# Filter layer of the edge phase: packed edge attributes and a block-diagonal weight table, one matmul per quad

A Trainium2 kernel in raw Bass, reviewed for correctness before it was run.

## The reference

~~~python
import numpy as np
import jax
import jax.numpy as jnp
def _softmax(x, axis=-1):
    return jax.nn.softmax(x, axis=axis)
def _gelu(x):
    return jax.nn.gelu(x, approximate=True)
def _silu(x):
    return jax.nn.silu(x)
def _sigmoid(x):
    return jax.nn.sigmoid(x)
def _layernorm(x, axis=-1, eps=1e-05):
    m = jnp.mean(x, axis=axis, keepdims=True)
    v = jnp.var(x, axis=axis, keepdims=True)
    return (x - m) / jnp.sqrt(v + eps)
def _scatter_add(tgt, idx, src, axis=0):
    return tgt.at[idx].add(src)
def _segment_sum(src, seg, n):
    return jax.ops.segment_sum(src, seg, n)
kernel_name = 'mk_gnn_resnorm_d1_gnn_r8_51b17e'
def setup_inputs(seed: int=0):
    np.random.seed(seed)
    _w = jnp.asarray
    def _rec_inputs():
        import jax
        import jax.numpy as jnp
        _gk = jax.random.key(seed)
        x = -8.776e-05 + 1 * jax.random.normal(jax.random.fold_in(_gk, 1), (12500, 128), jnp.float32)
        src = jax.random.randint(jax.random.fold_in(_gk, 2), (400000,), 0, 12500, jnp.int32)
        dst = jnp.minimum((12500 * jax.random.uniform(jax.random.fold_in(_gk, 3), (400000,)) ** 2.0).astype(jnp.int32), 99999)
        _o = jnp.argsort(dst, stable=True)
        src = src[_o]
        dst = dst[_o]
        edge_attr_20 = jax.random.uniform(jax.random.fold_in(_gk, 12), (400000, 20), jnp.float32, 0.0, 1)
        edge_weight = jax.random.uniform(jax.random.fold_in(_gk, 13), (400000,), jnp.float32, 0.0, 0.999998)
        return (x, src, dst, edge_attr_20, edge_weight)
    x, src, dst, edge_attr_20, edge_weight = _rec_inputs()
    def _L0_gnn_setup():
        import jax, jax.numpy as jnp
        import numpy as np
        import math
        LOG2 = math.log(2.0)
        def shifted_softplus(x):
            return jax.nn.softplus(x) - LOG2
        key = jax.random.key(seed)
        ks = jax.random.split(key, 12)
        n_atoms, n_pairs = (5000, 80000)
        d_basis, d_filt, n_rbf = (128, 128, 20)
        x = jax.random.normal(ks[0], (n_atoms, d_basis), dtype=jnp.float32)
        f_ij = jax.random.uniform(ks[1], (n_pairs, n_rbf), dtype=jnp.float32)
        idx_i = jax.random.randint(ks[2], (n_pairs,), 0, n_atoms)
        idx_j = jax.random.randint(ks[3], (n_pairs,), 0, n_atoms)
        rcut_ij = jax.random.uniform(ks[4], (n_pairs,), dtype=jnp.float32)
        s_in = 1.0 / math.sqrt(d_basis)
        s_f = 1.0 / math.sqrt(n_rbf)
        s_out = 1.0 / math.sqrt(d_filt)
        W_in = jax.random.uniform(ks[5], (d_filt, d_basis), minval=-s_in, maxval=s_in)
        b_in = jax.random.uniform(ks[6], (d_filt,), minval=-s_in, maxval=s_in)
        W_f = jax.random.uniform(ks[7], (d_filt, n_rbf), minval=-s_f, maxval=s_f)
        b_f = jax.random.uniform(ks[8], (d_filt,), minval=-s_f, maxval=s_f)
        W_out = jax.random.uniform(ks[9], (d_basis, d_filt), minval=-s_out, maxval=s_out)
        b_out = jax.random.uniform(ks[10], (d_basis,), minval=-s_out, maxval=s_out)
        return {'x': x, 'f_ij': f_ij, 'idx_i': idx_i, 'idx_j': idx_j, 'rcut_ij': rcut_ij, 'W_in': W_in, 'b_in': b_in, 'W_f': W_f, 'b_f': b_f, 'W_out': W_out, 'b_out': b_out}
    _L0_gnn_all = _L0_gnn_setup()
    _L0_gnn_in = {k: v for k, v in _L0_gnn_all.items() if k in ('W_in', 'b_in', 'W_f', 'b_f', 'W_out', 'b_out')}
    del _L0_gnn_all
    return {'x': x, 'src': src, 'dst': dst, 'edge_attr_20': edge_attr_20, 'edge_weight': edge_weight, 'L0_gnn_W_in': _L0_gnn_in['W_in'], 'L0_gnn_b_in': _L0_gnn_in['b_in'], 'L0_gnn_W_f': _L0_gnn_in['W_f'], 'L0_gnn_b_f': _L0_gnn_in['b_f'], 'L0_gnn_W_out': _L0_gnn_in['W_out'], 'L0_gnn_b_out': _L0_gnn_in['b_out']}
def reference(x, src, dst, edge_attr_20, edge_weight, L0_gnn_W_in, L0_gnn_b_in, L0_gnn_W_f, L0_gnn_b_f, L0_gnn_W_out, L0_gnn_b_out):
    import jax
    import jax.numpy as jnp
    def _L0_gnn_ref(x, f_ij, idx_i, idx_j, rcut_ij, W_in, b_in, W_f, b_f, W_out, b_out):
        import jax, jax.numpy as jnp
        import numpy as np
        import math
        LOG2 = math.log(2.0)
        def shifted_softplus(x):
            return jax.nn.softplus(x) - LOG2
        n_atoms = x.shape[0]
        h = x @ W_in.T + b_in
        Wij = shifted_softplus(f_ij @ W_f.T + b_f) * rcut_ij[:, None]
        x_ij = h[idx_j] * Wij
        agg = jax.ops.segment_sum(x_ij, idx_i, num_segments=n_atoms)
        return shifted_softplus(agg @ W_out.T + b_out)
    x = _layernorm(x + _L0_gnn_ref(x, edge_attr_20, src, dst, edge_weight, L0_gnn_W_in, L0_gnn_b_in, L0_gnn_W_f, L0_gnn_b_f, L0_gnn_W_out, L0_gnn_b_out), axis=-1)
    return x
_drawn_inputs = setup_inputs
def setup_inputs(seed=0):
    import zlib
    import numpy as np
    out = dict(_drawn_inputs(seed))
    spreads = {}
    factors = {}
    for name, (base, spread) in spreads.items():
        noise = np.random.default_rng([zlib.crc32(name.encode()), seed]).standard_normal(out[name].shape)
        drawn = base * np.exp(spread * noise) if base else spread * noise
        out[name] = jnp.asarray(drawn.astype(out[name].dtype))
    for name, factor in factors.items():
        out[name] = (out[name] * factor).astype(out[name].dtype)
    return out
~~~

## The kernel before

This version passed the check below.

Parts that the change does not touch are left out, as marked.

~~~python
from contextlib import ExitStack
import concourse.bass as bass
from concourse import mybir
ALU = mybir.AluOpType
ACT = mybir.ActivationFunctionType
AX_X = mybir.AxisListType.X
F32 = mybir.dt.float32
BF16 = mybir.dt.bfloat16
I32 = mybir.dt.int32
P = 128
QUAD = 4
QE = QUAD * P
GROUP = 2
GT = GROUP * QUAD
GE = GROUP * QE
REPLICAS = QUAD
EPS = 1e-5
C_SRC, C_WEIGHT, C_DUMMY, C_NODE = 0, GT, 2 * GT, 3 * GT
COLS = 3 * GT + 1
CREDIT = 4
HS = 5
def after(k):
    return k + CREDIT + 1
def quad_of(i, j):
    return i * (2 * GROUP) + j
def group_of(i, j):
    return i * 2 + j // GROUP
def prepare(nc, t):
    A_, S = t["dram"], t["sbuf"]
    cols_all, dst_all, ident, tri = S["cols_all"], S["dst_all"], S["ident"], S["tri"]
    nodes_pad, tiles, groups = t["nodes_pad"], t["tiles"], t["groups"]
    blocks = -(-groups // P)
    hi_mask = (-(-t["nodes"] // P) * P - 1)
    hi_mask = (1 << hi_mask.bit_length()) - P
    nq = nodes_pad // QE
    passes = nq // HS
    assert nq % HS == 0 and hi_mask < (1 << 15)
    with ExitStack() as ctx:
        def sb(name, shape, dt):
            return ctx.enter_context(nc.sbuf_tensor(f"{name}_sb", shape, dt))
        def sem(name):
            return ctx.enter_context(nc.semaphore(f"{name}_sem"))
        nat = sb("nat", [P, 2, tiles], I32)
        hi_int = sb("hi_int", [P, tiles], I32)
        hi_row = sb("hi_row", [P, 2, tiles], BF16)
        lo_row = sb("lo_row", [P, 2, tiles], BF16)
        src_col = sb("src_col", [P, tiles], I32)
        w_col = sb("w_col", [P, tiles], F32)
        dst_g = sb("dst_g", [P, blocks, GE], I32)
        least = sb("least", [P, blocks], F32)
        most = sb("most", [P, blocks], F32)
        span = sb("span", [P, blocks], F32)
        wide = sb("wide", [P, blocks], F32)
        wide_any = sb("wide_any", [P, 1], F32)
        base_int = sb("base_int", [P, blocks], I32)
        base_bc = sb("base_bc", [P, groups], I32)
        part_i = sb("part_i", [P, 1], I32)
        part = sb("part", [P, 1], F32)
# ... lines 59 to 61 left out
        zeros = sb("zeros", [P, nodes_pad // 8], F32)
        xT = sb("xT", [P, HS, QE], F32)
        h_sb = sb("h_sb", [P, HS, QE], F32)
        w_in = sb("w_in", [P, P], F32)
        b_in = sb("b_in", [P, P], F32)
        h_ps = ctx.enter_context(nc.psum_tensor("h_ps", [P, HS, QE], F32))
        flag_ps = ctx.enter_context(nc.psum_tensor("flag_ps", [P, QE], F32))
        dstg_in, nat_in, dnat_in = sem("dstg_in"), sem("nat_in"), sem("dnat_in")
        col_in, w_in_sem, wts_in, tab_in = sem("col_in"), sem("w_in_sem"), sem("wts_in"), sem("tab_in")
        xT_in = [sem(f"xT_in{s}") for s in range(HS)]
        h_out = [sem(f"h_out{s}") for s in range(HS)]
        rows_out, base_out, base_in, basebc_in = (sem("rows_out"), sem("base_out"), sem("base_in"),
                                                  sem("basebc_in"))
        zeroed, zeros_set, part_set, dummy_set = sem("zeroed"), sem("zeros_set"), sem("part_set"), sem("dummy_set")
        consts_set, lims_set, lims_done, span_done = (sem("consts_set"), sem("lims_set"), sem("lims_done"),
                                                      sem("span_done"))
        base_done, flag_mm, flag_done, hi_masked = sem("base_done"), sem("flag_mm"), sem("flag_done"), sem("hi_masked")
        hi_done, lo_done, cols_set, h_mm, h_done = (sem("hi_done"), sem("lo_done"), sem("cols_set"), sem("h_mm"),
                                                    sem("h_done"))
        iota_done, attr_ones, sel_zero, sel_set = (sem("iota_done"), sem("attr_ones"), sem("sel_zero"),
                                                   sem("sel_set"))
        masks_base, masks_done, weights_set = sem("masks_base"), sem("masks_done"), sem("weights_set")
        block = ctx.enter_context(nc.Block())
        @block.sync
        def _(sp):
            for b in range(blocks):
                n = min(P, groups - b * P)
                sp.dma_start(dst_g[0:n, b, :], A_["dst_g"][b * P:b * P + n]).then_inc(dstg_in, 16)
            sp.dma_start(w_in[:], A_["w_inT"]).then_inc(wts_in, 16)
            sp.dma_start(b_in[:], A_["b_in"]).then_inc(wts_in, 16)
            sp.dma_start(nat[:, 0, :], A_["src_nat"]).then_inc(nat_in, 16)
            sp.dma_start(nat[:, 1, :], A_["dst_nat"]).then_inc(dnat_in, 16)
            sp.dma_start(src_col[:], A_["src_col"]).then_inc(col_in, 16)
            sp.dma_start(w_col[:], A_["w_col"]).then_inc(w_in_sem, 16)
            sp.dma_start(dst_all[:], A_["dst_col"]).then_inc(tab_in, 16)
            sp.dma_start(S["w_f"][:], A_["w_fT"]).then_inc(tab_in, 16)
            sp.dma_start(S["w_out"][:], A_["w_outT"]).then_inc(tab_in, 16)
            sp.dma_start(S["b_out"][:], A_["b_out"]).then_inc(tab_in, 16)
            def load_x(i, s, again):
                if again:
                    sp.wait_ge(h_mm, i * HS + (s + 1 - HS))
                sp.dma_start(xT[:, s, :], A_["xT"][:, bass.ds(i * (HS * QE) + s * QE, QE)]).then_inc(xT_in[s], 16)
            for s in range(HS):
                load_x(0, s, False)
            sp.wait_ge(base_done, 1)
            for b in range(blocks):
                n = min(P, groups - b * P)
                sp.dma_start(A_["bases"][b * P:b * P + n], base_int[0:n, b:b + 1]).then_inc(base_out, 16)
            with sp.Fori(1, passes) as i:
                for s in range(HS):
                    load_x(i, s, True)
            sp.wait_ge(base_out, 16 * blocks)
            bases_row = A_["bases"].rearrange("g a -> a g")
            sp.dma_start(S["base_row"][:], bases_row[:, 0:groups]).then_inc(base_in, 16)
            sp.dma_start(base_bc[:], bases_row[:, 0:groups].broadcast_to([P, groups])).then_inc(basebc_in, 16)
            sp.wait_ge(hi_done, 2)
            sp.wait_ge(lo_done, 2)
            for a in range(2):
                for r, half in ((2 * a, hi_row), (2 * a + 1, lo_row)):
                    sp.dma_start(A_["rows"][r].rearrange("(p c) -> p c", p=P), half[:, a, :]).then_inc(rows_out, 16)
            sp.wait_ge(rows_out, 64)
            sp.wait_ge(base_in, 16)
            sp.wait_ge(tab_in, 64)
        @block.gpsimd
        def _(pool):
            nc.gpsimd.memset(zeros[:], 0.0).then_inc(zeros_set, 1)
            nc.gpsimd.iota(part_i[:], pattern=[[0, 1]], base=0, channel_multiplier=1).then_inc(iota_done, 1)
            nc.gpsimd.memset(ones_sq[:], 1.0).then_inc(masks_base, 1)
            pool.wait_ge(zeros_set, 1)
            step = nodes_pad // 8
            for q in range(8):
                for r in range(REPLICAS):
                    flat = A_["agg"][r].rearrange("(p a) f -> p (a f)", p=P)
                    n = nodes_pad // 8
                    pool.dma_start(flat[:, q * n:(q + 1) * n], zeros[:]).then_inc(zeroed, 16)
            pool.wait_ge(masks_base, 1)
            nc.gpsimd.affine_select(out=tri[:], in_=ones_sq[:], compare_op=ALU.is_ge, fill=0.0, base=0,
                                    pattern=[[-1, P]], channel_multiplier=1).then_inc(masks_done, 1)
# ... lines 140 to 142 left out
            nc.gpsimd.tensor_copy(cols_all[:, :, C_WEIGHT:C_WEIGHT + GT],
                                  w_col[:].rearrange("p (g t) -> p g t", t=GT)).then_inc(weights_set, 1)
            pool.wait_ge(weights_set, 1)
            pool.wait_ge(masks_done, 2)
            pool.wait_ge(zeroed, 16 * 8 * REPLICAS)
        @block.scalar
        def _(act):
            def store_h(i, s):
                act.wait_ge(h_done, i * HS + (s + 1))
                rows = A_["h"][bass.ds(i * (HS * QE) + s * QE, QE)].rearrange("(p t) f -> p (t f)", t=QUAD)
                act.dma_start(rows, h_sb[:, s, :]).then_inc(h_out[s], 16)
            with act.Fori(0, passes) as i:
# ... lines 155 to 159 left out
            for s in range(HS):
                act.wait_ge(h_out[s], 16 * passes)
        @block.tensor
        def _(pe):
            pe.wait_ge(wts_in, 32)
            def products(i, s, again):
                pe.wait_ge(xT_in[s], i * 16 + 16)
                if again:
                    pe.wait_ge(h_done, i * HS + (s + 1 - HS))
                x_s = xT[:, s, :].rearrange("k (p t) -> k p t", t=QUAD)
                for q in range(QUAD):
                    mm = nc.tensor.matmul(h_ps[:, s, q * P:(q + 1) * P], x_s[:, :, q], w_in[:], start=True, stop=True)
                mm.then_inc(h_mm, 1)
            for s in range(HS):
                products(0, s, False)
            with pe.Fori(1, passes) as i:
                for s in range(HS):
                    products(i, s, True)
            pe.wait_ge(span_done, 3)
            nc.tensor.matmul(flag_ps[0:1, 0:1], wide_any[:], ones_col[:], start=True, stop=True).then_inc(flag_mm, 1)
        @block.vector
        def _(dve):
            nc.vector.memset(least[:], 0.0).then_inc(lims_set, 1)
            nc.vector.memset(most[:], 0.0).then_inc(lims_set, 1)
            nc.vector.memset(ones_col[:], 1.0)
            nc.vector.memset(S["ones_row"][:], 1.0)
            nc.vector.memset(S["half"][:], 0.5)
            nc.vector.memset(S["minus_half"][:], -0.5)
            nc.vector.memset(S["attr"][:], 1.0)
            nc.vector.memset(S["sel_src"][:], 0.0).then_inc(sel_zero, 1)
            nc.vector.memset(S["sel_dst"][:], 1.0).then_inc(sel_zero, 1)
            dve.wait_ge(sel_zero, 2)
            nc.vector.memset(S["sel_src"][0:2, :], 1.0)
            nc.vector.memset(S["sel_dst"][0:2, :], 0.0).then_inc(sel_set, 1)
            dve.wait_ge(dstg_in, 16 * blocks)
            dve.wait_ge(lims_set, 2)
            for b in range(blocks):
                n = min(P, groups - b * P)
                nc.vector.tensor_reduce(least[0:n, b:b + 1], dst_g[0:n, b, :], AX_X, ALU.min).then_inc(lims_done, 1)
                nc.vector.tensor_reduce(most[0:n, b:b + 1], dst_g[0:n, b, :], AX_X, ALU.max).then_inc(lims_done, 1)
            dve.wait_ge(lims_done, 2 * blocks)
            nc.vector.tensor_copy(base_int[:], least[:]).then_inc(base_done, 1)
            nc.vector.tensor_tensor(span[:], most[:], least[:], ALU.subtract).then_inc(span_done, 1)
            dve.wait_ge(span_done, 1)
            nc.vector.tensor_scalar(wide[:], span[:], float(P - 1), None, ALU.is_gt).then_inc(span_done, 1)
            dve.wait_ge(span_done, 2)
            nc.vector.tensor_reduce(wide_any[:], wide[:], AX_X, ALU.add).then_inc(span_done, 1)
            def split(a, arrived):
                dve.wait_ge(arrived, 16)
                if a:
                    dve.wait_ge(hi_done, a)
                nc.vector.tensor_scalar(hi_int[:], nat[:, a, :], hi_mask, None, ALU.bitwise_and).then_inc(hi_masked, 1)
                dve.wait_ge(hi_masked, a + 1)
                nc.vector.tensor_tensor(lo_row[:, a, :], nat[:, a, :], hi_int[:], ALU.subtract).then_inc(lo_done, 1)
            def add_bias(i, s, again):
# ... lines 215 to 217 left out
                nc.vector.tensor_tensor(h_sb[:, s, :].rearrange("p (t f) -> p t f", t=QUAD),
                                        h_ps[:, s, :].rearrange("p (t f) -> p t f", t=QUAD),
                                        b_in[:].rearrange("p (a f) -> p a f", a=1).broadcast_to([P, QUAD, P]),
                                        ALU.add).then_inc(h_done, 1)
            dve.wait_ge(wts_in, 32)
            for s in range(HS):
                add_bias(0, s, False)
            with dve.Fori(1, passes) as i:
                for s in range(HS):
                    add_bias(i, s, True)
            split(0, nat_in)
            dve.wait_ge(iota_done, 1)
            nc.vector.tensor_copy(part[:], part_i[:]).then_inc(part_set, 1)
            dve.wait_ge(part_set, 1)
            nc.vector.tensor_scalar(dummy[:], part[:], float(t["nodes"]), None, ALU.add).then_inc(dummy_set, 1)
            dve.wait_ge(col_in, 16)
            nc.vector.tensor_copy(cols_all[:, :, C_SRC:C_SRC + GT],
                                  src_col[:].rearrange("p (g t) -> p g t", t=GT)).then_inc(cols_set, 1)
            dve.wait_ge(dummy_set, 1)
            nc.vector.tensor_scalar(cols_all[:, :, C_DUMMY:C_DUMMY + GT],
                                    src_col[:].rearrange("p (g t) -> p g t", t=GT), -1.0, dummy[:, 0:1],
                                    ALU.mult, ALU.add).then_inc(cols_set, 1)
            split(1, dnat_in)
            dve.wait_ge(flag_mm, 1)
            nc.vector.tensor_copy(S["flag"][:], flag_ps[0:1, 0:1]).then_inc(flag_done, 1)
            dve.wait_ge(basebc_in, 16)
            nc.vector.tensor_scalar(cols_all[:, :, C_NODE], base_bc[:], part[:, 0:1], None,
                                    ALU.add).then_inc(cols_set, 1)
            dve.wait_ge(cols_set, 3)
            dve.wait_ge(flag_done, 1)
            dve.wait_ge(sel_set, 1)
def edges(nc, t):
    A_, S = t["dram"], t["sbuf"]
    cols_all, dst_all, ident, tri = S["cols_all"], S["dst_all"], S["ident"], S["tri"]
    groups = t["groups"]
    quads = groups * GROUP
    passes = (groups - 1) // 2
    rest = quads - 4 * passes
    with ExitStack() as ctx:
        def sb(name, shape, dt):
            return ctx.enter_context(nc.sbuf_tensor(f"{name}_sb", shape, dt))
        def psum(name, shape):
            return ctx.enter_context(nc.psum_tensor(name, shape, F32))
        def sem(name):
            return ctx.enter_context(nc.semaphore(f"{name}_sem"))
        attr = S["attr"]
        KA = attr.shape[0]
        rows = sb("rows", [4, 2, GE], BF16)
        window = sb("window", [P, 2, P], F32)
        cols = sb("cols", [P, 2, COLS], F32)
# ... lines 268 to 281 left out
        dst_ps = psum("dst_ps", [P, QE])
        filt_ps = psum("filt_ps", [P, 2, QE])
        gath_ps = psum("gath_ps", [P, 2, QE])
        sum_ps = psum("sum_ps", [P, 2, QE])
        loads_in = [sem(f"loads_in{s}") for s in range(2)]
        gathered = [sem(f"gathered{s}") for s in range(2)]
        scattered = [sem(f"scattered{r}") for r in range(REPLICAS)]
# ... lines 289 to 304 left out
        def both_ways(eng, body):
            wide = eng.value_load(S["flag"][0:1, 0:1], min_val=0, max_val=groups)
            with eng.If(wide == 0):
                body(True)
            with eng.Else():
                body(False)
        def steps(eng, step, local, head=()):
            for j in head:
                step(0, j, local)
            with eng.Fori(0, passes) as i:
                for j in range(4):
                    step(i, j, local)
            for j in range(rest):
                step(passes, j, local, last=True)
        def beyond(j, last):
            return last and j >= rest
        @block.sync
        def _(sp):
            def load(i, g, local):
                s = g % 2
                group = i * 2 + g
                sp.wait_ge(linear_done, after((group - 2) * GROUP + 1))
                sp.wait_ge(spread_done, after((group - 2) * GROUP + 1))
                sp.dma_start(attr[0:KA - 1, s, :], A_["attrT"][:, bass.ds(group * GE, GE)]).then_inc(loads_in[s], 16)
                sp.dma_start(rows[:, s, :], A_["rows"][:, bass.ds(group * GE, GE)]).then_inc(loads_in[s], 16)
                if local:
                    sp.wait_ge(gather_done, after((group - 2) * GROUP + 1))
                    base = sp.value_load(S["base_row"][0:1, bass.ds(group, 1)], min_val=0, max_val=t["nodes"] - 1)
                    sp.dma_start(window[:, s, :], A_["h"][bass.ds(base, P)]).then_inc(loads_in[s], 16)
            def body(local):
                with sp.Fori(0, passes) as i:
                    for g in range(2):
                        load(i, g, local)
                for g in range(rest // GROUP):
                    load(passes, g, local)
            both_ways(sp, body)
        def loads(local):
            return 48 if local else 32
        @block.tensor
        def _(pe):
            for s in (spread_done, gather_done, linear_done, sum_done):
                pe.sem_inc(s, CREDIT)
            def arrived(i, j, local):
                pe.wait_ge(loads_in[(j // GROUP) % 2], (i + (j // GROUP) // 2 + 1) * loads(local))
            def spread(i, j, local):
                k, g, e = quad_of(i, j), (j // GROUP) % 2, (j % GROUP) * QE
                arrived(i, j, local)
                pe.wait_ge(merge_done, after(k - 1))
                nc.tensor.matmul(src_ps[:], S["sel_src"][:], rows[:, g, e:e + QE], start=True, stop=True)
                if local:
                    pe.wait_ge(onehot_done, after(k - 1))
                mm = nc.tensor.matmul(dst_ps[:], S["sel_dst"][:], rows[:, g, e:e + QE], start=True, stop=True)
                mm.then_inc(spread_done, 1)
            def linear(i, j, local):
                k, g, e = quad_of(i, j), (j // GROUP) % 2, (j % GROUP) * QE
                arrived(i, j, local)
                pe.wait_ge(filt_done, after(k - 2))
                for q in range(QUAD):
                    mm = nc.tensor.matmul(filt_ps[:, j % 2, q * P:(q + 1) * P], attr[:, g, e + q * P:e + (q + 1) * P],
                                          S["w_f"][:], start=True, stop=True)
                mm.then_inc(linear_done, 1)
            def gather(i, j, local):
                k, g = quad_of(i, j), (j // GROUP) % 2
                pe.wait_ge(onehot_done, after(k))
                pe.wait_ge(msg_done, after(k - 2))
                for q in range(QUAD):
                    mm = nc.tensor.matmul(gath_ps[:, j % 2, q * P:(q + 1) * P], onehot[:, j % 2, q * P:(q + 1) * P],
                                          window[:, g, :], start=True, stop=True)
                mm.then_inc(gather_done, 1)
            def merge_sources(i, j):
                k = quad_of(i, j)
                pe.wait_ge(merge_done, after(k))
                pe.wait_ge(msg_done, after(k))
                pe.wait_ge(stage_done, after(k - 2))
                for q in range(QUAD):
                    sl = slice(q * P, (q + 1) * P)
                    mm = nc.tensor.matmul(sum_ps[:, j % 2, sl], merge[:, j % 2, sl], msg[:, j % 2, sl],
                                          start=True, stop=True)
                mm.then_inc(sum_done, 1)
            def step(i, j, local, last=False):
                if local and not beyond(j + 1, last):
# ... lines 386 to 397 left out
        def _(dve):
            for s in (onehot_done, merge_done, target_done, filt_done, msg_done, moved_done, cols_done):
                dve.sem_inc(s, CREDIT)
            def begin(i, j, local):
                k, s, g, c = quad_of(i, j), j % 2, (j // GROUP) % 2, (j % GROUP) * QUAD
                group = group_of(i, j)
                if j % GROUP == 0:
                    dve.wait_ge(msg_done, after(k - 3))
                    if not local:
                        nc.vector.tensor_copy(dst_i[:, g, :], dst_all[:, bass.ds(group * GT, GT)])
                    nc.vector.tensor_copy(cols[:, g, :], cols_all[:, bass.ds(group, 1), :].rearrange("p a c -> p (a c)")
                                          ).then_inc(cols_done, 1)
                dve.wait_ge(cols_done, after(group))
                dve.wait_ge(spread_done, after(k))
                if local:
                    dve.wait_ge(gather_done, after(k - 2))
                    nc.vector.tensor_scalar(onehot[:, s, :], dst_ps[:], cols[:, g, C_NODE:C_NODE + 1], None,
                                            ALU.is_equal).then_inc(onehot_done, 1)
                dve.wait_ge(sum_done, after(k - 2))
                for q in range(QUAD):
                    sl = slice(q * P, (q + 1) * P)
                    ins = nc.vector.scalar_tensor_tensor(out=merge[:, s, sl], in0=src_ps[:, sl],
                                                         scalar=cols[:, g, C_SRC + c + q:C_SRC + c + q + 1],
                                                         in1=tri[:], op0=ALU.is_equal, op1=ALU.mult,
                                                         accum_out=count[:, s, q:q + 1])
                ins.then_inc(merge_done, 1)
            def targets_a(i, j):
                k, s, g, c = quad_of(i, j), j % 2, (j // GROUP) % 2, (j % GROUP) * QUAD
                dve.wait_ge(merge_done, after(k))
                nc.vector.scalar_tensor_tensor(out=moved[:, s, :], in0=count[:, s, :], scalar=1.5,
                                               in1=cols[:, g, C_DUMMY + c:C_DUMMY + c + QUAD],
                                               op0=ALU.is_gt, op1=ALU.mult).then_inc(moved_done, 1)
            def targets_b(i, j):
                k, s, g, c = quad_of(i, j), j % 2, (j // GROUP) % 2, (j % GROUP) * QUAD
                dve.wait_ge(moved_done, after(k))
                dve.wait_ge(landed, after(k - 4) * QUAD)
                nc.vector.tensor_tensor(target[:, j % 4, :], moved[:, s, :], cols[:, g, C_SRC + c:C_SRC + c + QUAD],
                                        ALU.add).then_inc(target_done, 1)
            def softplus(i, j):
                k, s = quad_of(i, j), j % 2
                dve.wait_ge(log_done, after(k))
                dve.wait_ge(msg_done, after(k - 1))
                nc.vector.scalar_tensor_tensor(out=filt[:], in0=filt_ps[:, s, :], scalar=0.0, in1=logp[:, s, :],
                                               op0=ALU.max, op1=ALU.add).then_inc(filt_done, 1)
            def messages(i, j, local):
                k, s, g, c = quad_of(i, j), j % 2, (j // GROUP) % 2, (j % GROUP) * QUAD
                dve.wait_ge(filt_done, after(k))
                if local:
# ... lines 446 to 450 left out
                for q in range(QUAD):
                    sl = slice(q * P, (q + 1) * P)
                    ins = nc.vector.scalar_tensor_tensor(out=msg[:, s, sl], in0=filt[:, sl],
                                                         scalar=cols[:, g, C_WEIGHT + c + q:C_WEIGHT + c + q + 1],
                                                         in1=rows_of_h[:, s, sl], op0=ALU.mult, op1=ALU.mult)
                ins.then_inc(msg_done, 1)
            def step(i, j, local, last=False):
# ... lines 458 to 470 left out
        def _(act):
            for s in (size_done, exp_done, log_done, stage_done):
                act.sem_inc(s, CREDIT)
            def chain(i, j):
                k, s = quad_of(i, j), j % 2
                act.wait_ge(linear_done, after(k))
                act.wait_ge(exp_done, after(k - 2))
                nc.scalar.activation(size[:, s, :], filt_ps[:, s, :], ACT.Abs).then_inc(size_done, 1)
                act.wait_ge(size_done, after(k))
                act.wait_ge(log_done, after(k - 2))
# ... lines 481 to 498 left out
        def _(pool):
            pool.sem_inc(landed, CREDIT * QUAD)
            def gather_rows(i, j):
# ... lines 502 to 505 left out
                for q in range(QUAD):
                    nc.gpsimd.indirect_dma_start(
                        gath[:, s, q * P:(q + 1) * P], None, A_["h"],
                        bass.IndirectOffsetOnAxis(ap=dst_i[:, g, c + q:c + q + 1], axis=0)).then_inc(gathered[s], 16)
            def add(i, j, first):
                k = quad_of(i, j)
                pool.wait_ge(target_done, after(k))
                pool.wait_ge(stage_done, after(k))
                for q in range(QUAD):
# ... lines 515 to 517 left out
                    nc.gpsimd.indirect_dma_start(
                        A_["agg"][q], bass.IndirectOffsetOnAxis(ap=target[:, j % 4, q:q + 1], axis=0),
                        stage[:, j % 4, q * P:(q + 1) * P], None, compute_op=ALU.add).then_inc(scattered[q], 16)
            def step(i, j, local, last=False, first=False):
                if not local and not beyond(j + 1, last):
# ... lines 523 to 537 left out
def finish(nc, t):
    A_, S = t["dram"], t["sbuf"]
# ... lines 540 to 546 left out
    NIN = REPLICAS + 1
    with ExitStack() as ctx:
        def sb(name, shape, dt=F32):
            return ctx.enter_context(nc.sbuf_tensor(f"{name}_sb", shape, dt))
        def psum(name, shape):
            return ctx.enter_context(nc.psum_tensor(name, shape, F32))
        def sem(name):
            return ctx.enter_context(nc.semaphore(f"{name}_sem"))
# ... lines 555 to 606 left out
        def _(pool):
# ... lines 608 to 624 left out
            steps(pool, step)
        @block.tensor
        def _(pe):
            for s in (turned, linear_done):
                pe.sem_inc(s, CREDIT)
            def turn(i, j):
                k, s = quad_of(i, j), j % 2
                pe.wait_ge(pair_a_done, after(k))
                pe.wait_ge(pair_b_done, after(k))
                pe.wait_ge(turned_sb, after(k - 2))
                for q in range(QUAD):
                    sl = slice(q * P, (q + 1) * P)
                    nc.tensor.matmul(aggT_ps[:, s, sl], pair_a[:, s, sl], ident[:], start=True, stop=False)
                    mm = nc.tensor.matmul(aggT_ps[:, s, sl], pair_b[:, s, sl], ident[:], start=False, stop=True)
                mm.then_inc(turned, 1)
            def linear(i, j):
                k, s = quad_of(i, j), j % 2
                pe.wait_ge(turned_sb, after(k))
                pe.wait_ge(soft_done, after(k - 2))
                for q in range(QUAD):
                    sl = slice(q * P, (q + 1) * P)
                    nc.tensor.matmul(out_ps[:, s, sl], aggT[:, s, sl], S["w_out"][:], start=True, stop=False)
                    mm = nc.tensor.matmul(out_ps[:, s, sl], S["ones_row"][:], S["b_out"][:], start=False, stop=True)
                mm.then_inc(linear_done, 1)
            def step(i, j, last=False):
                if not beyond(j + 1, last):
# ... lines 651 to 655 left out
        def _(act):
# ... lines 657 to 659 left out
            def copy_turned(i, j):
                k, s = quad_of(i, j), j % 2
                act.wait_ge(turned, after(k))
                act.wait_ge(linear_done, after(k - 2))
                nc.scalar.copy(aggT[:, s, :], aggT_ps[:, s, :]).then_inc(turned_sb, 1)
            def chain(i, j):
                k, s = quad_of(i, j), j % 2
                act.wait_ge(linear_done, after(k))
                act.wait_ge(exp_done, after(k - 2))
# ... lines 669 to 676 left out
            def store(i, j, last=False):
                k, s = quad_of(i, j), j % 4
                n = tail // QUAD if last and j == rest - 1 else P
                act.wait_ge(norm_done, after(k))
                act.dma_start(A_["out"][bass.ds(k * QE, n * QUAD)].rearrange("(p t) f -> p (t f)", t=QUAD),
                              normed[0:n, s, :]).then_inc(stored[s], 16)
            def step(i, j, last=False):
# ... lines 684 to 692 left out
        def _(dve):
            for s in (pair_a_done, soft_done, res_done, stats_done, moments_done, varep_done, norm_done):
                dve.sem_inc(s, CREDIT)
            def add_pair(i, j):
                k, s = quad_of(i, j), j % 4
                dve.wait_ge(parts_in[s], (i + j // 4 + 1) * (16 * NIN))
                dve.wait_ge(turned, after(k - 2))
                nc.vector.tensor_tensor(pair_a[:, j % 2, :], part_sum[:, s, 0, :], part_sum[:, s, 1, :],
                                        ALU.add).then_inc(pair_a_done, 1)
            def normalise(i, j, again, add_next):
                k, s = quad_of(i, j), j % 2
                dve.wait_ge(log_done, after(k))
                dve.wait_ge(res_done, after(k - 1))
# ... lines 706 to 720 left out
                dve.wait_ge(moments_done, after(k))
                nc.vector.tensor_scalar(varep[:, s, :], moments[:, s, :, 1], EPS, None, ALU.add).then_inc(varep_done, 1)
                dve.wait_ge(rstd_done, after(k))
                if again:
                    dve.wait_ge(stored[j % 4], (i + j // 4) * 16)
                for q in range(QUAD):
                    sl = slice(q * P, (q + 1) * P)
                    ins = nc.vector.tensor_scalar(normed[:, j % 4, sl], res[:, sl], moments[:, s, q, 0:1],
                                                  rstd[:, s, q:q + 1], ALU.subtract, ALU.mult)
                ins.then_inc(norm_done, 1)
            def step(i, j, last=False, again=True):
                normalise(i, j, again, add_next=not beyond(j + 2, last))
            add_pair(0, 0)
            add_pair(0, 1)
            for j in range(4):
                step(0, j, again=False)
            with dve.Fori(1, passes) as i:
                for j in range(4):
                    step(i, j)
            for j in range(rest):
                step(passes, j, last=True)
def schnet_block(nc, xT, x, dst_g, src_nat, dst_nat, src_col, dst_col, w_col, attrT, w_inT, b_in, w_fT, w_outT,
                 b_out, out):
    nodes = x.shape[0]
    groups = dst_g.shape[0]
    edges_pad = groups * GE
    nodes_pad = xT.shape[1]
    KA = w_fT.shape[0]
    assert nodes_pad >= nodes + P
    with ExitStack() as ctx:
        def sb(name, shape, dt=F32):
            return ctx.enter_context(nc.sbuf_tensor(f"{name}_sb", shape, dt))
        dram = dict(xT=xT, x=x, dst_g=dst_g, src_nat=src_nat, dst_nat=dst_nat, src_col=src_col, dst_col=dst_col,
                    w_col=w_col, attrT=attrT, w_inT=w_inT, b_in=b_in, w_fT=w_fT, w_outT=w_outT, b_out=b_out, out=out)
        dram["h"] = nc.dram_tensor("h", (nodes_pad, P), F32, kind="Internal").ap()
        dram["rows"] = nc.dram_tensor("index_rows", (4, edges_pad), BF16, kind="Internal").ap()
        dram["bases"] = nc.dram_tensor("bases", (-(-groups // P) * P, 1), I32, kind="Internal").ap()
        dram["agg"] = [nc.dram_tensor(f"agg{r}", (nodes_pad, P), F32, kind="Internal").ap() for r in range(REPLICAS)]
        sbuf = dict(
            cols_all=sb("cols_all", [P, groups, COLS]),
            dst_all=sb("dst_all", [P, groups * GT], I32),
            attr=sb("attr", [KA, 2, GE]),
            ident=sb("ident", [P, P]),
            tri=sb("tri", [P, P]),
            w_f=sb("w_f", [KA, P]),
            w_out=sb("w_out", [P, P]),
            b_out=sb("b_out", [1, P]),
            ones_row=sb("ones_row", [1, P]),
            half=sb("half", [P, 1]),
            minus_half=sb("minus_half", [P, QUAD]),
            sel_src=sb("sel_src", [4, P], BF16),
            sel_dst=sb("sel_dst", [4, P], BF16),
            base_row=sb("base_row", [1, groups], I32),
            flag=sb("flag", [1, 1], I32),
        )
        t = dict(dram=dram, sbuf=sbuf, nodes=nodes, nodes_pad=nodes_pad, groups=groups, tiles=groups * GT)
        prepare(nc, t)
        edges(nc, t)
        finish(nc, t)
def layouts(x, src, dst, edge_attr_20, edge_weight, L0_gnn_W_in, L0_gnn_b_in, L0_gnn_W_f, L0_gnn_b_f, L0_gnn_W_out,
            L0_gnn_b_out):
    import numpy as np
    nodes, E = x.shape[0], src.shape[0]
    groups = -(-E // GE)
    pad = groups * GE - E
    nodes_pad = -(-(nodes + P) // (HS * QE)) * (HS * QE)
    src = np.pad(np.asarray(src), (0, pad), mode="edge")
    dst = np.pad(np.asarray(dst), (0, pad), mode="edge")
    w = np.pad(np.asarray(edge_weight), (0, pad))
    attr = np.pad(np.asarray(edge_attr_20), ((0, pad), (0, 0)))
    c = np.ascontiguousarray
    return {
        "xT": c(np.pad(np.asarray(x), ((0, nodes_pad - nodes), (0, 0))).T),
        "x": c(x),
        "dst_g": c(dst.reshape(groups, GE)),
        "src_nat": c(src.reshape(P, -1)),
        "dst_nat": c(dst.reshape(P, -1)),
        "src_col": c(src.reshape(-1, P).T),
        "dst_col": c(dst.reshape(-1, P).T),
        "w_col": c(w.reshape(-1, P).T),
        "attrT": c(attr.T),
        "w_inT": c(np.asarray(L0_gnn_W_in).T),
        "b_in": c(np.tile(np.asarray(L0_gnn_b_in)[None, :], (P, 1))),
        "w_fT": c(np.concatenate([np.asarray(L0_gnn_W_f).T, np.asarray(L0_gnn_b_f)[None, :]])),
        "w_outT": c(np.asarray(L0_gnn_W_out).T),
        "b_out": c(np.asarray(L0_gnn_b_out)[None, :]),
    }
def kernel(**inputs):
    import concourse.bacc as _bacc
    from concourse.bass_utils import run_bass_kernel_spmd as _run
    nc = _bacc.Bacc("TRN2", target_bir_lowering=False, num_devices=1)
    arrays = {f"in_{n}": a for n, a in layouts(**inputs).items()}
    args = [nc.dram_tensor(n, a.shape, mybir.dt.from_np(a.dtype), kind="ExternalInput").ap() for n, a in arrays.items()]
    out = nc.dram_tensor("out", inputs["x"].shape, F32, kind="ExternalOutput").ap()
    schnet_block(nc, *args, out)
    return _run(nc, [arrays], core_ids=[0]).results[0]["out"]
~~~

## The change

The filter layer ran four small matmuls per quad, each contracting only 21 rows (20 attributes and a ones row). The change stacks the attributes of a quad's four tiles on 80 partitions, adds one shared ones row, and multiplies by a block-diagonal weight table of shape [81, 512] whose last row repeats the bias. One matmul then fills the whole PSUM bank of the quad. The host lays the attributes out in stacked order, and `prepare` zeroes the table and loads its blocks by DMA.

~~~diff
--- before.py
+++ after.py
@@ -33,8 +33,9 @@
     hi_mask = (-(-t["nodes"] // P) * P - 1)
     hi_mask = (1 << hi_mask.bit_length()) - P
     nq = nodes_pad // QE
     passes = nq // HS
+    NA = A_["w_fT"].shape[0]
     assert nq % HS == 0 and hi_mask < (1 << 15)
     with ExitStack() as ctx:
         def sb(name, shape, dt):
             return ctx.enter_context(nc.sbuf_tensor(f"{name}_sb", shape, dt))
@@ -79,8 +80,9 @@
         hi_done, lo_done, cols_set, h_mm, h_done = (sem("hi_done"), sem("lo_done"), sem("cols_set"), sem("h_mm"),
                                                     sem("h_done"))
         iota_done, attr_ones, sel_zero, sel_set = (sem("iota_done"), sem("attr_ones"), sem("sel_zero"),
                                                    sem("sel_set"))
+        wf_zero, wf_in = sem("wf_zero"), sem("wf_in")
         masks_base, masks_done, weights_set = sem("masks_base"), sem("masks_done"), sem("weights_set")
         block = ctx.enter_context(nc.Block())
         @block.sync
         def _(sp):
@@ -93,9 +95,13 @@
             sp.dma_start(nat[:, 1, :], A_["dst_nat"]).then_inc(dnat_in, 16)
             sp.dma_start(src_col[:], A_["src_col"]).then_inc(col_in, 16)
             sp.dma_start(w_col[:], A_["w_col"]).then_inc(w_in_sem, 16)
             sp.dma_start(dst_all[:], A_["dst_col"]).then_inc(tab_in, 16)
-            sp.dma_start(S["w_f"][:], A_["w_fT"]).then_inc(tab_in, 16)
+            sp.wait_ge(wf_zero, 1)
+            for q in range(QUAD):
+                sl = slice(q * P, (q + 1) * P)
+                sp.dma_start(S["w_f"][q * NA:(q + 1) * NA, sl], A_["w_fT"]).then_inc(wf_in, 16)
+                sp.dma_start(S["w_f"][QUAD * NA:QUAD * NA + 1, sl], A_["b_f"]).then_inc(wf_in, 16)
             sp.dma_start(S["w_out"][:], A_["w_outT"]).then_inc(tab_in, 16)
             sp.dma_start(S["b_out"][:], A_["b_out"]).then_inc(tab_in, 16)
             def load_x(i, s, again):
                 if again:
@@ -120,9 +126,10 @@
                 for r, half in ((2 * a, hi_row), (2 * a + 1, lo_row)):
                     sp.dma_start(A_["rows"][r].rearrange("(p c) -> p c", p=P), half[:, a, :]).then_inc(rows_out, 16)
             sp.wait_ge(rows_out, 64)
             sp.wait_ge(base_in, 16)
-            sp.wait_ge(tab_in, 64)
+            sp.wait_ge(tab_in, 48)
+            sp.wait_ge(wf_in, 32 * QUAD)
         @block.gpsimd
         def _(pool):
             nc.gpsimd.memset(zeros[:], 0.0).then_inc(zeros_set, 1)
             nc.gpsimd.iota(part_i[:], pattern=[[0, 1]], base=0, channel_multiplier=1).then_inc(iota_done, 1)
@@ -178,8 +185,9 @@
             pe.wait_ge(span_done, 3)
             nc.tensor.matmul(flag_ps[0:1, 0:1], wide_any[:], ones_col[:], start=True, stop=True).then_inc(flag_mm, 1)
         @block.vector
         def _(dve):
+            nc.vector.memset(S["w_f"][:], 0.0).then_inc(wf_zero, 1)
             nc.vector.memset(least[:], 0.0).then_inc(lims_set, 1)
             nc.vector.memset(most[:], 0.0).then_inc(lims_set, 1)
             nc.vector.memset(ones_col[:], 1.0)
             nc.vector.memset(S["ones_row"][:], 1.0)
@@ -324,9 +332,10 @@
                 s = g % 2
                 group = i * 2 + g
                 sp.wait_ge(linear_done, after((group - 2) * GROUP + 1))
                 sp.wait_ge(spread_done, after((group - 2) * GROUP + 1))
-                sp.dma_start(attr[0:KA - 1, s, :], A_["attrT"][:, bass.ds(group * GE, GE)]).then_inc(loads_in[s], 16)
+                sp.dma_start(attr[0:KA - 1, s, :], A_["attrT"][:, bass.ds(group * (GROUP * P), GROUP * P)]
+                             ).then_inc(loads_in[s], 16)
                 sp.dma_start(rows[:, s, :], A_["rows"][:, bass.ds(group * GE, GE)]).then_inc(loads_in[s], 16)
                 if local:
                     sp.wait_ge(gather_done, after((group - 2) * GROUP + 1))
                     base = sp.value_load(S["base_row"][0:1, bass.ds(group, 1)], min_val=0, max_val=t["nodes"] - 1)
@@ -355,14 +364,12 @@
                     pe.wait_ge(onehot_done, after(k - 1))
                 mm = nc.tensor.matmul(dst_ps[:], S["sel_dst"][:], rows[:, g, e:e + QE], start=True, stop=True)
                 mm.then_inc(spread_done, 1)
             def linear(i, j, local):
-                k, g, e = quad_of(i, j), (j // GROUP) % 2, (j % GROUP) * QE
+                k, g, e = quad_of(i, j), (j // GROUP) % 2, (j % GROUP) * P
                 arrived(i, j, local)
                 pe.wait_ge(filt_done, after(k - 2))
-                for q in range(QUAD):
-                    mm = nc.tensor.matmul(filt_ps[:, j % 2, q * P:(q + 1) * P], attr[:, g, e + q * P:e + (q + 1) * P],
-                                          S["w_f"][:], start=True, stop=True)
+                mm = nc.tensor.matmul(filt_ps[:, j % 2, :], attr[:, g, e:e + P], S["w_f"][:], start=True, stop=True)
                 mm.then_inc(linear_done, 1)
             def gather(i, j, local):
                 k, g = quad_of(i, j), (j // GROUP) % 2
                 pe.wait_ge(onehot_done, after(k))
@@ -738,32 +745,32 @@
                 for j in range(4):
                     step(i, j)
             for j in range(rest):
                 step(passes, j, last=True)
-def schnet_block(nc, xT, x, dst_g, src_nat, dst_nat, src_col, dst_col, w_col, attrT, w_inT, b_in, w_fT, w_outT,
+def schnet_block(nc, xT, x, dst_g, src_nat, dst_nat, src_col, dst_col, w_col, attrT, w_inT, b_in, w_fT, b_f, w_outT,
                  b_out, out):
     nodes = x.shape[0]
     groups = dst_g.shape[0]
     edges_pad = groups * GE
     nodes_pad = xT.shape[1]
-    KA = w_fT.shape[0]
+    KA = QUAD * w_fT.shape[0] + 1
     assert nodes_pad >= nodes + P
     with ExitStack() as ctx:
         def sb(name, shape, dt=F32):
             return ctx.enter_context(nc.sbuf_tensor(f"{name}_sb", shape, dt))
         dram = dict(xT=xT, x=x, dst_g=dst_g, src_nat=src_nat, dst_nat=dst_nat, src_col=src_col, dst_col=dst_col,
-                    w_col=w_col, attrT=attrT, w_inT=w_inT, b_in=b_in, w_fT=w_fT, w_outT=w_outT, b_out=b_out, out=out)
+                    w_col=w_col, attrT=attrT, w_inT=w_inT, b_in=b_in, w_fT=w_fT, b_f=b_f, w_outT=w_outT, b_out=b_out, out=out)
         dram["h"] = nc.dram_tensor("h", (nodes_pad, P), F32, kind="Internal").ap()
         dram["rows"] = nc.dram_tensor("index_rows", (4, edges_pad), BF16, kind="Internal").ap()
         dram["bases"] = nc.dram_tensor("bases", (-(-groups // P) * P, 1), I32, kind="Internal").ap()
         dram["agg"] = [nc.dram_tensor(f"agg{r}", (nodes_pad, P), F32, kind="Internal").ap() for r in range(REPLICAS)]
         sbuf = dict(
             cols_all=sb("cols_all", [P, groups, COLS]),
             dst_all=sb("dst_all", [P, groups * GT], I32),
-            attr=sb("attr", [KA, 2, GE]),
+            attr=sb("attr", [KA, 2, GROUP * P]),
             ident=sb("ident", [P, P]),
             tri=sb("tri", [P, P]),
-            w_f=sb("w_f", [KA, P]),
+            w_f=sb("w_f", [KA, QE]),
             w_out=sb("w_out", [P, P]),
             b_out=sb("b_out", [1, P]),
             ones_row=sb("ones_row", [1, P]),
             half=sb("half", [P, 1]),
@@ -797,12 +804,13 @@
         "dst_nat": c(dst.reshape(P, -1)),
         "src_col": c(src.reshape(-1, P).T),
         "dst_col": c(dst.reshape(-1, P).T),
         "w_col": c(w.reshape(-1, P).T),
-        "attrT": c(attr.T),
+        "attrT": c(attr.reshape(groups * GROUP, QUAD, P, -1).transpose(1, 3, 0, 2).reshape(-1, groups * GROUP * P)),
         "w_inT": c(np.asarray(L0_gnn_W_in).T),
         "b_in": c(np.tile(np.asarray(L0_gnn_b_in)[None, :], (P, 1))),
-        "w_fT": c(np.concatenate([np.asarray(L0_gnn_W_f).T, np.asarray(L0_gnn_b_f)[None, :]])),
+        "w_fT": c(np.asarray(L0_gnn_W_f).T),
+        "b_f": c(np.asarray(L0_gnn_b_f)[None, :]),
         "w_outT": c(np.asarray(L0_gnn_W_out).T),
         "b_out": c(np.asarray(L0_gnn_b_out)[None, :]),
     }
 def kernel(**inputs):
~~~

## The check

The check is the build for the chip, then a run in the instruction-level simulator with its race detector on. The run must end, and the outputs must be finite and agree with the reference within bounds. The ways it can end:

A. it passes
B. a data race: two accesses to the same memory (SBUF, PSUM or DRAM) that nothing orders, a PSUM bank conflict among them
C. a semaphore race: a wait that different increments can meet, or an increment or clear that is not ordered with a wait and can change what the wait sees
D. deadlock or hang: instructions wait on each other for ever, whether the build finds the cycle, the simulator stops, or the run times out
E. NaN or inf turns up in an output or on the way
F. wrong values: finite, but they differ from the reference by more than the check allows
G. a read of memory that was never written or still holds another tile's data, or an access out of bounds
H. the build refuses the kernel: no space, an operand or instruction that the hardware rules do not allow, or a check of the builder such as low-precision accumulation
I. the chip stops the program with an error

## The review, before the run

**Building `w_f` (first risk).** Three parties touch it.
- The vector engine zeroes it with `nc.vector.memset(S["w_f"][:], 0.0).then_inc(wf_zero, 1)`, its first instruction, which waits on nothing.
- Sync runs `sp.wait_ge(wf_zero, 1)` before the eight DMAs that overwrite parts of it, so zero before data is ordered. Sync cannot block for ever there, because the memset depends on nothing.
- The eight destinations are disjoint. Weight block q takes rows 20q to 20q+19 and columns 128q to 128q+127. The bias pieces take row 80, one column block each. Every other byte keeps its zero, so the matmul reads no unwritten word.
- PE reads the table only in `edges`, after sync's final waits and the end of the block.

**Semaphore counts.** `wf_in` receives 8 × 16 = 128, and the wait is `32 * QUAD` = 128, the full total, so no partial set of completions can meet it. `tab_in` loses one DMA. `dst_all`, `w_out` and `b_out` remain, giving 48, and the wait was lowered to 48. `wf_zero` has one increment and one wait.

**The ones row.** `nc.vector.memset(S["attr"][:], 1.0)` covers the new [81, 2, 256] tile. The loads write `attr[0:KA - 1, s, :]`, which is rows 0 to 79, so row 80 stays 1 in both slots. The memset lies in the earlier block, as it did before.

**Layout.** There are 391 groups and 400384 padded edges. The host reshapes to (782, 4, 128, 20), transposes to (4, 20, 782, 128) and flattens to [80, 100096]. Row 20q+f, column 128·quad+p therefore holds attribute f of edge 512·quad+128q+p.
- The load takes 256 columns at `group * (GROUP * P)`. The last group, 390, ends at exactly 100096.
- `linear` takes `e = (j % GROUP) * P`, the quad's 128 columns.
- Output partition p, column 128q+d sums only block q plus the bias. The old four matmuls put the same value there.

**Matmul legality.** The stationary operand is [81, 128] and the moving operand is [81, 512], both fp32 and starting at partition 0. The output `filt_ps[:, j % 2, :]` is 512 fp32 words, exactly one 2 KiB bank. The Trainium skill's TensorE page (TensorE: Matmul & The Clock Gate) gives 128×512 as the moving limit for all dtypes. A single `start=True, stop=True` matmul leaves no accumulation group open. PSUM allocation is unchanged.

**Reuse of `attr` and `filt_ps`.** The slot reload still waits on `linear_done` at `after((group - 2) * GROUP + 1)`, the last quad that read the slot. `linear_done` still rises once per quad, on what is now the only matmul. `pe.wait_ge(filt_done, after(k - 2))` still protects the two banks. Each group still makes two or three DMAs on `loads_in[s]`, so `loads(local)` of 48 or 32 holds, including the tail (`rest` = 2, one group).

**Shapes and names.** `NA` = 20 comes from `w_fT`, which no longer carries the bias. `KA` = 81 in `schnet_block`, and `edges` takes it from `attr.shape[0]`. The order of `layouts` matches the parameter list, with `b_f` between `w_fT` and `w_outT` in both. `b_f` is in the `dram` dict. The DMA shapes agree: [20,128], [1,128] and [80,256].

**Space.** `w_f` grows from 512 to 2048 bytes per partition and `attr` shrinks from 8192 to 2048, a net saving. Two more semaphores stay far below 256, the count on the core, of which some are reserved.

**Numerics.** The extra terms are finite attributes times exact zeros. The bias is still a product with 1.0. No precision is lost.

**Least trusted place.** The DMA assembly of `w_f` deserves the least trust: partial-partition writes at rows 20, 40, 60 and 80 over a memset. The start partitions there concern only DMAs, since the engines address the tile from partition 0. The wait and the full count close the ordering.

Chances: A 93%, B 2%, C 1%, D 1%, E 0.5%, F 1%, G 0.5%, H 0.8%, I 0.2%.

Forecast: A

## The result

The version passed the check.

## Which parts matter

Each of these was run through the same check:

- the change without its part at lines 97 to 124 (from `sp.dma_start(S["w_f"][:], A_["w_fT"]).then_inc(tab_in, 16)`) of the kernel before: was refused by the build ("AssertionError: in_.size() = 2560, out.size() = 41472 in_.shape = (20, 128), out.shape = (81, 512) /   line 818, in kernel: schnet_block(nc, *args, out) /   line 779, in schnet_block: prepare(nc, t)")
- the change without its part at lines 182 to 328 (from `nc.vector.memset(least[:], 0.0).then_inc(lims_set, 1)`) of the kernel before: was refused by the build ("IndexError: For AP AP { tensor: Py(0x7fb5eb70a840), offset: Int(0), ap: BoxedI64Pairs([[100096, 80], [1, 100096]]), const_val: None, runtime_checks: RuntimeChecks(None), dep_tracking_offset: None }, index DynSlice(start=RuntimeValue(val=BinaryOp(left=RuntimeValue(val=BinaryOp(left=RuntimeValue(val=RegisterHandles(handles=(RegisterHandle(name="SP_SP_body_fori_473_i_snap_476", engine=SP),)), min_val=0, max_val=194, guaranteed_mod_val=0, out_of_modulus=1), right=RuntimeValue(val=2, min_val=2, max_val=2, guaranteed_mod_val=0, out_of_modulus=2), op=mult), min")

## Why

The version passed, so no race, hang or value error was found in this run. The two runs with a part left out were both refused by the build, one on operand sizes and one on an index out of bounds. They show that the parts depend on one another; they do not test the new ordering or the counts.

**Zero before data in `w_f`.** The vector engine's first instruction is `nc.vector.memset(S["w_f"][:], 0.0).then_inc(wf_zero, 1)`, which waits on nothing. Sync reaches `sp.wait_ge(wf_zero, 1)` before its eight DMAs into the table. Without that wait, a late zero could erase a block. Without the memset but with the wait, sync would stay there for ever. Without both, the 60 rows outside each column block's own weights and bias would be unwritten. Not run, all three: the run that drops the memset drops the new attribute load too, and the build stopped on the old load left in its place.

**Complete table before use.** Eight DMAs add 16 each to `wf_in`, 128 in all, and the wait is `sp.wait_ge(wf_in, 32 * QUAD)`, also 128. Because it asks for the full total, the order of completions does not matter. `tab_in` lost one DMA, and its wait fell from 64 to 48. Left at 64, it could never be met (not run).

**Table shape.** Keeping the old load was refused: "in_.size() = 2560, out.size() = 41472". That is 20 × 128 against 81 × 512. The old single DMA cannot fill the block-diagonal table, whose blocks sit at rows 20q and columns 128q, with the bias in row 80.

**Attribute layout.** The 400384 padded edges are 782 quads, so the packed array has 80 rows and 782 × 128 = 100096 columns. With the old load in `edges`, the build raised an IndexError on the array with "[[100096, 80], [1, 100096]]". The register's `max_val=194` gives a group up to 389 in the loop, and 389 × 1024 = 398336 lies outside the array. With the new offset `group * (GROUP * P)`, the last group's load ends at 391 × 256 = 100096.

**Row order.** `transpose(1, 3, 0, 2)` puts tile before attribute, so row 20q+f meets weight row f of block q. Swapping the first two axes would keep the shape [80, 100096] and every bound, yet pair attributes with the wrong weights. Only the value comparison would show it (not run).

**Ones row and zeros.** The loads write `attr[0:KA - 1, s, :]`, rows 0 to 79, so row 80 keeps the 1.0 of the memset. Terms off the diagonal are finite attributes times exact zero, so each output column keeps the terms of its old sum.

**PSUM and reuse.** One matmul writes `filt_ps[:, j % 2, :]`, 512 fp32 words, one bank. It still waits on `filt_done` at `after(k - 2)` and still raises `linear_done` once per quad. The waits of the sync loads and of the scalar chain therefore keep their meaning.

The evidence does not isolate the memset, the `wf_zero` wait, the `wf_in` wait or the transpose, and it says nothing about speed.

## On a chip

No chip run is shown. On the DMA side, the Trainium skill's page "DMA: Bandwidth & Descriptors" says that data is known to have landed only at the full semaphore count; the 128 asked of `wf_in` meets that for all eight table writes. The gain in time from one matmul of 512 columns instead of four of 128 is not measured by anything shown.

## The review in hindsight

The forecast A was right. The deciding step was treating the table's assembly as the main risk and closing it with both an order and a number: the memset before `sp.wait_ge(wf_zero, 1)`, then "`wf_in` receives 8 × 16 = 128, and the wait is `32 * QUAD` = 128". The layout paragraph did equal work. It derived 100096 columns and found that the last group ends exactly there. The refused build with the old load prints an array of that same width.

One statement was asserted and not counted: "Two more semaphores stay far below 256." In the printed lines `prepare` declares 47 semaphores, the two new ones included, so the conclusion holds for that phase.

## What to carry to other kernels

When several small matmuls are merged through a block-diagonal operand, check four things together: the zero fill is ordered before the partial writes, the wait asks for the full total of all pieces, the host's row order matches the table's block order, and the loop's offsets use the packed width. Builder checks can catch a piece left behind in shape or bounds, as in both refused runs. A change of row order that keeps the shape gives such a check nothing to refuse, so work it out index by index.
